# A change to a kernel

A Trainium2 kernel in raw Bass. Each change is traced through the code before it is run; then its result is given, and at the end why.

## The inputs

The reference program's inputs, by name, type and shape:

~~~text
L0_attn_x: float32 [2, 1024, 128]
L0_attn_Wq: float32 [128, 1024]
L0_attn_Wkv: float32 [128, 2048]
L0_attn_Wo: float32 [1024, 128]
L0_attn_bo: float32 [128]
L0_attn_rel_emb: float32 [32, 16]
L0_ffn_gate_w: float32 [8, 128]
L0_ffn_w1: float32 [8, 128, 256]
L0_ffn_w2: float32 [8, 256, 128]
L0_ffn_w3: float32 [8, 128, 256]
L1_attn_ln_gamma: float32 [128]
L1_attn_ln_beta: float32 [128]
L1_attn_light_qkv_w: float32 [128, 1536]
L1_attn_light_out_w: float32 [512, 128]
L1_attn_q_route_tok: float32 [128]
L1_attn_kv_route_tok: float32 [128]
L1_attn_heavy_gamma: float32 [128]
L1_attn_heavy_q_w: float32 [128, 512]
L1_attn_heavy_kv_w: float32 [8, 128, 128]
L1_attn_heavy_null_kv: float32 [2, 8, 64]
L1_attn_heavy_out_w: float32 [512, 128]
L1_attn_null_q_token: float32 [128]
L1_ffn_w_gate: float32 [352, 128]
L1_ffn_w_up: float32 [352, 128]
L1_ffn_w_down: float32 [128, 352]
~~~

## The kernel

This version passes the check below. Parts that the changes do not touch are left out, as marked.

~~~python
import math
from contextlib import ExitStack
import concourse.bass as bass
from concourse import mybir
FP32 = mybir.dt.float32
FP16 = mybir.dt.float16
I32 = mybir.dt.int32
ALU = mybir.AluOpType
ACT = mybir.ActivationFunctionType
AX = mybir.AxisListType
ds = bass.ds
P = 128
BATCH, SEQ, DIM = 2, 1024, 128
TOKENS = BATCH * SEQ
TILES = TOKENS // P
TPB = SEQ // P
BANK = 512
LN_EPS = 1e-5
DH = 64
L0_HEADS, L0_PAIRS = 16, 8
BUCKETS = 32
TABLE_W = (2 * TPB - 1) * P
EXPERTS, HIDDEN = 8, 256
L1_HEADS, L1_PAIRS = 8, 4
WINDOW = 64
MASKED = -1e30
SLOTS = 128
ROPE = DH // 2
class Shared:
    pass
def toeplitz_rows(vec, head):
    row = vec[ds(head, 1), 0:TABLE_W]
    return bass.AP(row.tensor, row.offset, [[1, P], [1, TABLE_W]])
# ... lines 34 to 82 stand in the diff
        std = held.enter_context(nc.sbuf_tensor(f"{name}_std", [P, TILES], FP32))
# ... lines 84 to 124 stand in the diff
                    else:
# ... lines 126 to 137 stand in the diff
    KB = SEQ // P
    UNITS = L0_PAIRS * BATCH
    PER_STEP = 4
    LOOK, RING = 3, 4
    PROJ = 6
    STACK_DMAS = [(h, row, n, src) for h in range(2)
                  for row, n, src in ((0, 0, 0), (1, 0, 1), (0, 1, 2), (1, 1, 2), (0, 2, 3), (1, 2, 3))]
    STACKED = 16 * len(STACK_DMAS)
    sem = nc.alloc_semaphore
    weights_in, tables_in = [sem(f"w_in{i}") for i in range(2)], [sem(f"table_in{i}") for i in range(2)]
# ... lines 148 to 154 left out
    with ExitStack() as held:
        W = held.enter_context(nc.sbuf_tensor("w_qkv", [P, 2, 3, P], FP32))
        table = held.enter_context(nc.sbuf_tensor("bias_table", [P, 2, 2, TABLE_W], FP32))
        parts = held.enter_context(nc.sbuf_tensor("qk_parts", [P, 4, SEQ], FP16))
        stacked = held.enter_context(nc.sbuf_tensor("qk_stacked", [P, 2, 2, 3, SEQ], FP16))
        vT = held.enter_context(nc.sbuf_tensor("vT", [P, BANK], FP32))
        v = held.enter_context(nc.sbuf_tensor("v", [P, 2, KB, P], FP32))
        probs = held.enter_context(nc.sbuf_tensor("probs", [P, RING, SEQ], FP32))
        neg_max = held.enter_context(nc.sbuf_tensor("neg_max", [P, RING], FP32))
        sums = held.enter_context(nc.sbuf_tensor("row_sums", [P, RING], FP32))
        inv = held.enter_context(nc.sbuf_tensor("row_inv", [P, RING], FP32))
        probsT = held.enter_context(nc.sbuf_tensor("probsT", [P, 2, 2, KB, GQ], FP32))
        scores = held.enter_context(nc.psum_tensor("scores", [P, 2, SEQ], FP32))
        turned = held.enter_context(nc.psum_tensor("turned", [P, SEQ], FP32))
        out_ps = held.enter_context(nc.psum_tensor("out_ps", [P, BANK], FP32))
        proj = held.enter_context(nc.psum_tensor("proj", [P, BANK], FP32))
        block = held.enter_context(nc.Block())
# ... lines 172 to 175 left out
        def _(sp):
            def load(pair, parity):
                for n, src in enumerate((Wq[:, ds(pair * P, P)], Wkv[:, ds(pair * P, P)],
                                         Wkv[:, ds(L0_HEADS * DH + pair * P, P)])):
                    sp.dma_start(W[:, parity, n, :], src).then_inc(weights_in[parity], 16)
                for h in range(2):
                    sp.dma_start(table[:, parity, h, :],
                                 toeplitz_rows(S.bias_vec, 2 * pair + h)).then_inc(tables_in[parity], 16)
            def stack(u, b):
                sp.wait_ge(proj_copied, PROJ * u + 4)
                for h, row, n, src in STACK_DMAS:
                    sp.dma_start(stacked[row * DH:(row + 1) * DH, b, h, n, :],
                                 parts[h * DH:(h + 1) * DH, src, :]).then_inc(parts_stacked, 16)
# ... lines 189 to 192 left out
            with sp.Fori(1, L0_PAIRS // 2) as it:
                for parity in range(2):
                    pair = 2 * it + parity
                    stack(BATCH * (pair - 1), 0)
                    sp.wait_ge(biased, (pair - 1) * BATCH * ROWS)
# ... lines 198 to 300 left out
        def _(dve):
            def bias_max(u, parity, r):
# ... lines 303 to 311 left out
                dve.tensor_tensor_reduce(probs[:, r % RING, :], scores[:, r % 2, :], table[:, parity, h, left:left + SEQ],
                                         -1.0, 3e38, ALU.add, ALU.min, neg_max[:, r % RING:r % RING + 1]).then_inc(biased, 1)
            def copy_projection(u, b, n):
# ... lines 315 to 319 left out
                if which < 2:
                    scale = DH ** -0.5 if which == 0 else 1.0
                    dve.tensor_scalar(parts[:, 2 * which, cols], proj[:, :], scale, None, ALU.mult).then_inc(high_ready, 1)
# ... lines 323 to 332 left out
            def invert_sum(u, r):
                R = ROWS * u + r
                dve.wait_ge(exp_done, R + 1)
                dve.reciprocal(inv[:, r % RING:r % RING + 1], sums[:, r % RING:r % RING + 1]).then_inc(sums_inverted, 1)
# ... lines 337 to 389 left out
        def _(pool):
            def scale(u, r):
                pool.wait_ge(sums_inverted, ROWS * u + r + 1)
                pool.tensor_tensor(probs[:, r % RING, :], probs[:, r % RING, :],
                                   inv[:, r % RING:r % RING + 1].broadcast_to([P, SEQ]), ALU.mult).then_inc(probs_scaled, 1)
            for r in range(ROWS):
                scale(0, r)
            with pool.Fori(1, UNITS) as u:
                for r in range(ROWS):
                    scale(u, r)
        @block.scalar
        def _(act):
            def exponent(u, r):
# ... lines 403 to 406 left out
                act.activation(probs[:, r % RING, :], probs[:, r % RING, :], ACT.Exp, bias=neg_max[:, r % RING:r % RING + 1],
                               scale=-1.0, accum_out=sums[:, r % RING:r % RING + 1]).then_inc(exp_done, 1)
            def copy_turned(u, r):
# ... lines 410 to 414 left out
                act.activation(probsT[:, g % 2, h, :, (qt % 2) * P:(qt % 2 + 1) * P],
                               turned[:, :].rearrange("p (a b) -> p a b", b=P), ACT.Copy).then_inc(turned_copied, 1)
# ... lines 417 to 420 left out
                        exponent(u, r + LOOK - 1)
                    elif not last_unit:
                        exponent(u + 1, r + LOOK - 1 - ROWS)
            for r in range(LOOK - 1):
                exponent(0, r)
            unit(0, False)
# ... lines 427 to 462 stand in the diff
    STEPS = EXPERTS * CHUNKS
    sem = nc.alloc_semaphore
    gate_in, logits_ready, logits_copied = sem("gate_in"), sem("logits_ready"), sem("logits_copied")
    chain, shifted, exped, weights_ready = sem("router_chain"), sem("router_shifted"), sem("router_exp"), sem("router_done")
    w_in = [sem(f"expert_in{i}") for i in range(2)]
    hidden_ready, silu_done, gated = sem("hidden_ready"), sem("silu_done"), sem("hidden_gated")
    y_ready, added = sem("expert_out_ready"), sem("expert_added")
    with ExitStack() as held:
        gateT = held.enter_context(nc.sbuf_tensor("gateT", [P, EXPERTS], FP32))
        logits = held.enter_context(nc.sbuf_tensor("logits", [P, TILES, EXPERTS], FP32))
        top = held.enter_context(nc.sbuf_tensor("route_max", [P, TILES], FP32))
# ... lines 474 to 476 left out
        inv = held.enter_context(nc.sbuf_tensor("route_inv", [P, TILES], FP32))
# ... lines 478 to 482 left out
        w2s = held.enter_context(nc.sbuf_tensor("w2s", [P, 2, HALVES, DIM], FP32))
        silu = held.enter_context(nc.sbuf_tensor("silu", [P, HALVES, BANK], FP32))
        hidden = held.enter_context(nc.sbuf_tensor("hidden", [P, 2, HALVES, BANK], FP32))
        logits_ps = held.enter_context(nc.psum_tensor("logits_ps", [P, BANK], FP32))
        hidden_ps = held.enter_context(nc.psum_tensor("hidden_ps", [P, HALVES, 2, BANK], FP32))
        y_ps = held.enter_context(nc.psum_tensor("y_ps", [P, 2, BANK], FP32))
        block = held.enter_context(nc.Block())
        @block.sync
        def _(sp):
            def load(e, parity):
                for n, w in enumerate((w1, w3)):
                    sp.dma_start(w13[:, parity, n, :], w[ds(e, 1), :, :].rearrange("e p n -> p (e n)")).then_inc(w_in[parity], 16)
                sp.dma_start(w2s[:, parity, :, :],
                             w2[ds(e, 1), :, :].rearrange("e (a p) n -> p (e a) n", p=P)).then_inc(w_in[parity], 16)
            sp.dma_start(gateT[:, :], gate_w.rearrange("e d -> d e"), allow_slow_non_contiguous=True).then_inc(gate_in, 16)
            load(0, 0)
            load(1, 1)
            with sp.Fori(0, EXPERTS // 2 - 1) as it:
                for parity in range(2):
                    sp.wait_ge(y_ready, CHUNKS * (2 * it + parity + 1))
                    load(2 * it + 2 + parity, parity)
        @block.tensor
        def _(pe):
# ... lines 506 to 510 left out
            def up(k, j, half):
                parity, c = (j // CHUNKS) % 2, j % CHUNKS
                if c == 0 and half == 0:
                    pe.wait_ge(w_in[parity], 48 * (k // (2 * CHUNKS) + 1))
# ... lines 515 to 520 left out
            def down(k, j):
                parity = (j // CHUNKS) % 2
                pe.wait_ge(gated, HALVES * k + HALVES)
                if not (isinstance(k, int) and k < 2):
                    pe.wait_ge(added, k - 1)
# ... lines 526 to 542 left out
        def _(act):
            act.wait_ge(shifted, 1)
            act.activation(expd[:, :, :], shift[:, :, :], ACT.Exp).then_inc(exped, 1)
            def step(k, half):
                act.wait_ge(hidden_ready, HALVES * k + half + 1)
                if not (isinstance(k, int) and k == 0):
                    act.wait_ge(gated, HALVES * (k - 1) + half + 1)
                act.activation(silu[:, half, :], hidden_ps[:, half, 0, :], ACT.Silu).then_inc(silu_done, 1)
            def steps(k0):
                for j in range(PER_LOOP):
                    for half in range(HALVES):
                        step(k0 + j, half)
            steps(0)
            with act.Fori(1, EXPERTS // 2) as it:
                steps(PER_LOOP * it)
        @block.vector
        def _(dve):
# ... lines 560 to 567 left out
            dve.tensor_tensor(shift[:, :, :], logits[:, :, :], top[:, :, None].broadcast_to([P, TILES, EXPERTS]),
                              ALU.subtract).then_inc(shifted, 1)
# ... lines 570 to 589 left out
            def add(k, j, e):
# ... lines 591 to 609 left out
def window_attention(nc, S, qkv_w):
# ... lines 611 to 614 left out
    KW, PADDED = P + 2 * PAD, SEQ + 2 * PAD
    VB = PADDED // P
    UNITS = L1_PAIRS * BATCH
    LOOK, RING = 3, 4
    PROJ, V_PARTS = 6, 3
    sem = nc.alloc_semaphore
    w_in, projected, proj_copied = sem("lw_in"), sem("l_projected"), sem("l_proj_copied")
# ... lines 622 to 624 left out
    inverted, scaled = sem("l_sums_inverted"), sem("l_probs_scaled")
# ... lines 626 to 629 left out
    with ExitStack() as held:
# ... lines 631 to 640 left out
        sums = held.enter_context(nc.sbuf_tensor("l_sums", [P, RING, 2], FP32))
        inv = held.enter_context(nc.sbuf_tensor("l_inv", [P, RING, 2], FP32))
        probsT = held.enter_context(nc.sbuf_tensor("l_probsT", [P, 2, 2, 2, P], FP32))
        scores = held.enter_context(nc.psum_tensor("l_scores", [P, 2, BANK], FP32))
        turned = held.enter_context(nc.psum_tensor("l_turned_ps", [P, BANK], FP32))
# ... lines 646 to 648 left out
        block = held.enter_context(nc.Block())
# ... lines 650 to 656 left out
        def _(sp):
            def load(pair):
                for n in range(3):
                    sp.dma_start(W[:, n, :], qkv_w[:, ds(n * L1_HEADS * DH + pair * P, P)]).then_inc(w_in, 16)
            load(0)
            sp.wait_ge(projected, BATCH * PROJ)
            load(1)
            sp.wait_ge(R.scored, 1)
            sp.dma_start(S.score_dram.rearrange("r (j c) -> (r j) c", c=R.SUB), R.e[:, :]).then_inc(R.hops, 16)
            sp.wait_ge(R.hops, R.SCORE_OUT)
            sp.dma_start(R.score4[:, :], S.score_dram).then_inc(R.hops, 16)
            sp.dma_start(R.left[:, 0, :], S.score_dram).then_inc(R.hops, 16)
            with sp.Fori(2, L1_PAIRS) as pair:
                sp.wait_ge(projected, BATCH * PROJ * pair)
                load(pair)
        @block.gpsimd
        def _(pool):
# ... lines 674 to 680 left out
            pool.affine_select(out=masks[:, :, :], in_=masks[:, :, :], compare_op=ALU.is_ge, fill=MASKED, base=0,
                               pattern=[[0, 3], [1, KW]], channel_multiplier=-1).then_inc(mask_link, 1)
            pool.wait_ge(mask_link, 1)
            pool.affine_select(out=masks[:, :, :], in_=masks[:, :, :], compare_op=ALU.is_ge, fill=MASKED,
                               base=2 * WINDOW, pattern=[[0, 3], [-1, KW]], channel_multiplier=1).then_inc(mask_link, 1)
# ... lines 686 to 688 left out
            def scale(u, r):
                step = ROWS * u + r
                pool.wait_ge(inverted, step + 1)
                if not zero_or(step - RING + 1):
                    pool.wait_ge(turned_ready, step - RING + 1)
                pool.tensor_tensor(probs_n[:, r % RING, :, :], probs[:, r % RING, :, :],
                                   inv[:, r % RING, :, None].broadcast_to([P, 2, KW]), ALU.mult).then_inc(scaled, 1)
# ... lines 696 to 797 left out
        def _(dve):
# ... lines 799 to 835 left out
            def descend(n):
# ... lines 837 to 840 left out
                if n + 2 < len(R.temps):
                    dve.tensor_scalar(R.relu[:, :], R.s[:, :], R.a[:, :], 0.0, ALU.add, ALU.max)
                    link(dve.scalar_tensor_tensor(R.m[:, :], R.a[:, :], -1.0, R.smax[:, :], ALU.mult, ALU.min))
                    dve.scalar_tensor_tensor(R.w[:, :], R.s[:, :], R.m[:, :], R.relu[:, :], ALU.subtract,
                                             ALU.subtract).then_inc(R.shifted, 1)
                else:
                    dve.tensor_scalar(R.w[:, :], R.s[:, :], R.a[:, :], 0.0, ALU.add, ALU.min).then_inc(R.shifted, 1)
# ... lines 848 to 887 left out
        def _(act):
            def exponent(u, r):
                step = ROWS * u + r
                act.wait_ge(masked, step + 1)
                if not zero_or(step - RING + 1):
                    act.wait_ge(scaled, step - RING + 1)
                    act.wait_ge(inverted, step - RING + 1)
# ... lines 895 to 922 left out
            def exponentials(n):
                act.wait_ge(R.shifted, n + 1)
                if n + 1 < len(R.temps):
                    act.activation(R.e[:, :], R.w[:, :], ACT.Exp, scale=1.0 / R.temps[n], accum_out=R.part[:, :]).then_inc(R.expd, 1)
                else:
                    act.activation(R.e[:, :], R.w[:, :], ACT.Exp, scale=1.0 / R.temps[n]).then_inc(R.scored, 1)
# ... lines 929 to 951 left out
            exponent(0, 1)
            for b in range(BATCH):
                unit(b, b, False, DESCENT[b])
            exponentials(len(R.temps) - 1)
            with act.Fori(1, L1_PAIRS - 1) as pair:
                for b in range(BATCH):
# ... lines 958 to 997 stand in the diff
    LOGK = math.log(SLOTS * 9.0 / 8.0)
    S_OUT, S_IN, SCORE_OUT, SCORE_IN, RANK_OUT, RANK_IN = 16, 48, 64, 96, 112, 144
    def __init__(self, nc, held):
        cur, self.temps = 4.0, []
        for _ in range(20):
            self.temps.append(max(cur, 0.03))
            cur = max(cur * 0.7, 0.03)
        self.temps.append(cur)
        sem = nc.alloc_semaphore
# ... lines 1007 to 1010 left out
        def tensor(name, *shape):
            return held.enter_context(nc.sbuf_tensor(name, list(shape), FP32))
        self.s4, self.s = tensor("s4", self.ROWS, SEQ), tensor("s128", P, self.SUB)
# ... lines 1014 to 1018 left out
        self.score4, self.left = tensor("score4", self.ROWS, SEQ), tensor("left4", self.ROWS, 2, SEQ)
        self.best8 = tensor("best8", self.ROWS, 8)
def add_scaled_log(dve, link, work, dst, value, factor, base):
# ... lines 1022 to 1024 left out
    dve.tensor_scalar(above, m, math.sqrt(2.0), None, ALU.add)
    link(dve.tensor_scalar(below, m, math.sqrt(2.0), 2.0 * factor, ALU.subtract, ALU.mult))
    link(dve.reciprocal(m, above))
    dve.tensor_scalar(k.bitcast(I32), bits, 23, None, ALU.logical_shift_right)
    link(dve.tensor_tensor(v, below, m, ALU.mult))
    dve.tensor_scalar(k, k.bitcast(I32), -126.5, factor * math.log(2.0), ALU.add, ALU.mult)
    link(dve.tensor_tensor(v2, v, v, ALU.mult))
    unit = (2.0 * factor) ** 2
    dve.tensor_tensor(k, k, base, ALU.add)
    link(dve.tensor_scalar(series, v2, 1.0 / (9.0 * unit ** 4), 1.0 / (7.0 * unit ** 3), ALU.mult, ALU.add))
# ... lines 1035 to 1041 stand in the diff
        self.tok_in, self.s_ready, self.s_copied = sem("tok_in"), sem("s_ready"), sem("s_copied")
        self.blocks_ready, self.blocks_copied = sem("blocks_ready"), sem("blocks_copied")
        self.own_link, self.gb_in = sem("own_link"), sem("ln_gb_in")
        self.toks = held.enter_context(nc.sbuf_tensor("toks", [P, 2], FP32))
        self.s_rows = held.enter_context(nc.sbuf_tensor("s_rows", [2, TOKENS], FP32))
        self.s_ps = held.enter_context(nc.psum_tensor("s_ps", [2, 3, BANK], FP32))
        self.blocks_ps = held.enter_context(nc.psum_tensor("blocks_ps", [P, BANK], FP32))
    def sync(self, sp):
        R, S, a = self.S.route, self.S, self.a
        for n, name in enumerate(("L1_attn_q_route_tok", "L1_attn_kv_route_tok")):
            sp.dma_start(self.toks[:, n:n + 1], a[name].rearrange("(p o) -> p o", o=1)).then_inc(self.tok_in, 16)
        for n, name in enumerate(("L1_attn_ln_gamma", "L1_attn_ln_beta")):
            sp.dma_start(self.gb[:, n:n + 1], a[name].rearrange("(p o) -> p o", o=1)).then_inc(self.gb_in, 16)
        sp.wait_ge(self.s_copied, 4)
        sp.dma_start(S.s_dram, self.s_rows[:, :]).then_inc(R.hops, 16)
        sp.wait_ge(R.hops, R.S_OUT)
        sp.dma_start(R.s[:, :], S.s_dram.rearrange("r (j c) -> (r j) c", c=R.SUB)).then_inc(R.hops, 16)
        sp.dma_start(R.s4[:, :], S.s_dram.rearrange("r (b n) -> (r b) n", b=BATCH)).then_inc(R.hops, 16)
    def gpsimd(self, pool):
        R = self.S.route
        pool.memset(R.own4[:, :], 1.0).then_inc(self.own_link, 1)
        pool.wait_ge(self.own_link, 1)
        pool.affine_select(out=R.own4[:, :], in_=R.own4[:, :], compare_op=ALU.is_ge, fill=0.0, base=0,
                           pattern=[[1, P]], channel_multiplier=-R.SUB).then_inc(self.own_link, 1)
        pool.wait_ge(self.own_link, 2)
        pool.affine_select(out=R.own4[:, :], in_=R.own4[:, :], compare_op=ALU.is_ge, fill=0.0, base=R.SUB - 1,
                           pattern=[[-1, P]], channel_multiplier=R.SUB).then_inc(R.own_ready, 1)
    def tensor(self, pe):
        R, S = self.S.route, self.S
        pe.wait_ge(self.tok_in, 32)
        for c in range(4):
            if c == 3:
                pe.wait_ge(self.s_copied, 1)
            pe.matmul(self.s_ps[:, c % 3, :], self.toks[:, :], S.XT[:, c * BANK:(c + 1) * BANK],
                      start=True, stop=True).then_inc(self.s_ready, 1)
        pe.wait_ge(R.own_ready, 1)
        pe.matmul(self.blocks_ps[:, 0:P], R.own4[:, :], R.own4[:, :], start=True, stop=True).then_inc(self.blocks_ready, 1)
    def vector(self, dve):
        R = self.S.route
        for c in range(4):
            dve.wait_ge(self.s_ready, c + 1)
            dve.tensor_copy(self.s_rows[:, c * BANK:(c + 1) * BANK], self.s_ps[:, c % 3, :]).then_inc(self.s_copied, 1)
        dve.wait_ge(self.blocks_ready, 1)
        dve.tensor_copy(R.same_row[:, :], self.blocks_ps[:, 0:P]).then_inc(self.blocks_copied, 1)
    def scalar(self, act):
        act.wait_ge(self.gb_in, 32)
def route_slots(nc, S, a):
    R = S.route
    ROWS = R.ROWS
    sem = nc.alloc_semaphore
    hops, chain, iota_ready, ranked = R.hops, sem("slots_chain"), sem("iota_ready"), sem("ranked")
    columns_ready, places_in = sem("columns_ready"), sem("places_in")
    wo_in, light_ready, light_added = sem("lwo_in"), sem("light_out_ready"), sem("light_added")
    last_left = R.left[:, R.ROUNDS % 2, :]
    with ExitStack() as held:
# ... lines 1097 to 1105 left out
        wo = held.enter_context(nc.sbuf_tensor("lwo", [P, L1_PAIRS, DIM], FP32))
        light_ps = held.enter_context(nc.psum_tensor("light_ps", [P, TILES // 4, BANK], FP32))
        col_ps = held.enter_context(nc.psum_tensor("col_ps", [P, TPB, 2, ROWS], FP32))
        block = held.enter_context(nc.Block())
        @block.sync
        def _(sp):
            sp.dma_start(wo[:, :, :], a["L1_attn_light_out_w"].rearrange("(a p) n -> p a n", p=P)).then_inc(wo_in, 16)
            for b in range(BATCH):
                sp.dma_start(S.src[:, b * TPB:(b + 1) * TPB, DIM:DIM + 2 * ROPE],
                             a["rope_table"].rearrange("(i p) n -> p i n", p=P)).then_inc(places_in, 16)
            sp.wait_ge(ranked, 1)
            sp.dma_start(S.rank_dram, slot4[:, :]).then_inc(hops, 16)
            sp.wait_ge(hops, R.RANK_OUT)
            for b in range(BATCH):
                sp.dma_start(slot_rows[:, b, :], S.rank_dram[b, :].partition_broadcast(P)).then_inc(hops, 16)
            sp.wait_ge(places_in, 32)
        @block.gpsimd
        def _(pool):
            pool.memset(ones4[:, :], 1.0).then_inc(iota_ready, 1)
            pool.iota(number[:, :], pattern=[[1, SLOTS]], base=1, channel_multiplier=0,
                      allow_small_or_imprecise_dtypes=True).then_inc(iota_ready, 1)
            pool.iota(slot_of_p[:, :], pattern=[[1, 1]], base=1, channel_multiplier=1,
                      allow_small_or_imprecise_dtypes=True).then_inc(iota_ready, 1)
        @block.tensor
        def _(pe):
# ... lines 1131 to 1136 left out
            pe.wait_ge(wo_in, 16)
# ... lines 1138 to 1146 left out
        def _(dve):
# ... lines 1148 to 1157 left out
            dve.tensor_tensor(slot4[:, :], place[:, :], chosen[:, :], ALU.mult).then_inc(ranked, 1)
# ... lines 1159 to 1167 left out
            def add_light(g):
                dve.wait_ge(light_ready, g + 1)
                rows = S.X[:, 4 * g:4 * g + 4, :].rearrange("p a b -> p (a b)")
# ... lines 1171 to 1178 left out
def routed_attention(nc, S, a):
# ... lines 1180 to 1183 left out
    sem = nc.alloc_semaphore
    w_in, picked, picked_copied = sem("h_in"), sem("h_picked"), sem("h_picked_copied")
    kvw_turned, kvw_copied, chain, nv_ready = sem("kvw_turned"), sem("kvw_copied"), sem("h_chain"), sem("null_v_ready")
    squared, rooted, normed, xs_turned, xs_copied = sem("h_squared"), sem("h_rooted"), sem("h_normed"), sem("h_xs_turned"), sem("h_xs_copied")
# ... lines 1188 to 1192 left out
    with ExitStack() as held:
# ... lines 1194 to 1196 left out
        wo = held.enter_context(nc.sbuf_tensor("h_wo", [P, L1_PAIRS, DIM], FP32))
        gamma = held.enter_context(nc.sbuf_tensor("h_gamma", [P, 1], FP32))
# ... lines 1199 to 1215 left out
        top = held.enter_context(nc.sbuf_tensor("h_top", [P, L1_HEADS], FP32))
# ... lines 1217 to 1219 left out
        inv = held.enter_context(nc.sbuf_tensor("h_inv", [P, L1_HEADS], FP32))
# ... lines 1221 to 1225 left out
        ps = held.enter_context(nc.psum_tensor("h_ps", [P, 8, BANK], FP32))
        block = held.enter_context(nc.Block())
# ... lines 1228 to 1245 left out
        def _(pool):
            pool.wait_ge(w_in, 176)
            pool.affine_select(out=null_v_diag[:, :, :], in_=null_v[:, None, :].broadcast_to([L1_HEADS, L1_HEADS, DH]),
                               compare_op=ALU.is_equal, fill=0.0, base=0, pattern=[[-1, L1_HEADS], [0, DH]],
                               channel_multiplier=1).then_inc(nv_ready, 1)
        @block.tensor
        def _(pe):
# ... lines 1253 to 1287 left out
            def scores(b):
# ... lines 1289 to 1292 left out
                for n, h in enumerate(ORDER):
                    rows = slice((h % 2) * DH, (h % 2 + 1) * DH)
# ... lines 1295 to 1336 left out
        def _(act):
# ... lines 1338 to 1344 left out
            act.activation(xsT[:, :, :].rearrange("p a b -> p (a b)"), ps[:, 6, :], ACT.Copy,
                           scale=gamma[:, 0:1]).then_inc(xs_copied, 1)
# ... lines 1347 to 1455 left out
def fp4_scale_and_round(dve, link, first_wait, work, src):
    top, inv, y, expo, scale, magic, rounded = work
    shape = [src.shape[0], src.shape[1], 16]
    link(dve.tensor_reduce(top, src, AX.X, ALU.max, apply_absolute_value=True))
# ... lines 1460 to 1467 left out
def fp4_ffn(nc, S, w_gate, w_up, w_down, out):
# ... lines 1469 to 1473 left out
    GT = 2
    GROUPS, GC = TILES // GT, GT * P
    HALF = TILES // 2 * DIM
    X0, GATE_UP, DOWN, X1, JOBS = range(5)
    LINKS = 7
    sem = nc.alloc_semaphore
    w_in, chain, rounded_ready, unshifted, rounded_done = sem("f_in"), sem("f_chain"), sem("f_rounded"), sem("f_unshifted"), sem("f_job_done")
    w_turned, w_copied, x_turned, x_copied = sem("f_w_turned"), sem("f_w_copied"), sem("f_x_turned"), sem("f_x_copied")
    picked, up_ready, silu_done, gated = sem("f_x_picked"), sem("f_up"), sem("f_silu"), sem("f_gated")
    h_turned, h_copied, y_ready, added, stored = sem("f_h_turned"), sem("f_h_copied"), sem("f_y"), sem("f_added"), sem("stored")
    with ExitStack() as held:
# ... lines 1485 to 1492 left out
        scale = held.enter_context(nc.sbuf_tensor("f_scale", [P, 2, HALF // 16], FP32))
        magic = held.enter_context(nc.sbuf_tensor("f_magic", [P, 2, HALF], FP32))
        rounded = held.enter_context(nc.sbuf_tensor("f_rounded_y", [P, 2, HALF], FP32))
# ... lines 1496 to 1503 left out
        h_ps = held.enter_context(nc.psum_tensor("f_h_ps", [P, GT, BANK], FP32))
        y_ps = held.enter_context(nc.psum_tensor("f_y_ps", [P, 2, BANK], FP32))
        block = held.enter_context(nc.Block())
# ... lines 1507 to 1518 left out
        def _(sp):
            for n, w in enumerate((w_gate, w_up)):
                sp.dma_start(wraw[:, n, :, :], w.rearrange("(m p) d -> p m d", p=WROWS)).then_inc(w_in, 16)
            sp.dma_start(wdraw[:, :], w_down).then_inc(w_in, 16)
            for part in range(4):
                n = TILES // 4
                sp.wait_ge(added, n // GT * (part + 1))
                b, lo = part // 2, part % 2 * n * P
                sp.dma_start(out[b, lo:lo + n * P, :].rearrange("(i p) d -> p i d", p=P),
                             S.X[:, part * n:(part + 1) * n, :]).then_inc(stored, 16)
            sp.wait_ge(stored, 64)
# ... lines 1530 to 1592 left out
        def _(act):
# ... lines 1594 to 1609 left out
            for m, (lo, rows) in enumerate(HB):
                act.activation(wdT[0:rows, m, :], up_ps[0:rows, 0, 1, m * P:(m + 1) * P], ACT.Copy).then_inc(w_copied, 1)
# ... lines 1612 to 1641 left out
        def _(pool):
            def finish(j, rows, cols, ring, dst):
                top, inv, y, expo, scales, shift, value = work(rows, cols, ring)
                pool.wait_ge(rounded_ready, j + 1)
                pool.tensor_tensor(value, value, shift, ALU.subtract).then_inc(unshifted, 1)
                pool.wait_ge(unshifted, j + 1)
                pool.tensor_tensor(blocks(dst), value, scales[:, :, None].broadcast_to([rows, cols // 16, 16]),
                                   ALU.mult).then_inc(rounded_done, 1)
# ... lines 1650 to 1661 left out
        def _(dve):
            def begin(j, rows, cols, ring, src):
# ... lines 1664 to 1671 left out
                fp4_scale_and_round(dve, link, first_wait, work(rows, cols, ring), blocks(src)).then_inc(rounded_ready, 1)
                assert step[0] == LINKS
            def group(g, ring):
                dve.wait_ge(silu_done, g + 1)
                dve.tensor_tensor(h[:, :, :], silu[:, :, :], up_ps[:, 1, :, 0:INNER], ALU.mult).then_inc(gated, 1)
                dve.wait_ge(gated, g + 1)
                begin(g + JOBS, P, GT * INNER, ring, h[:, :, :].rearrange("p a b -> p (a b)"))
            def add(g, ring):
                dve.wait_ge(y_ready, g + 1)
                rows = S.X[:, ds(g * GT, GT), :].rearrange("p t n -> p (t n)")
                dve.tensor_tensor(rows, rows, y_ps[:, ring, 0:GC], ALU.add).then_inc(added, 1)
            for j, (src, dst) in BEFORE.items():
                if j == GATE_UP:
                    dve.wait_ge(w_in, 48)
                begin(j, src.shape[0], src.shape[1], j % 2, src)
            for g in range(2):
                group(g, g)
            with dve.Fori(1, GROUPS // 2) as it:
                for ring in range(2):
                    group(2 * it + ring, ring)
                    add(2 * it + ring - 2, ring)
            for g in range(GROUPS - 2, GROUPS):
                add(g, g % 2)
GATHER_W = DIM + 2 * ROPE + 2
# ... lines 1696 to 1706 stand in the diff
          nc.sbuf_tensor("gathered_from", [P, TILES, GATHER_W], FP32) as S.src,
          nc.sbuf_tensor("slotT", [P, BATCH, SEQ], FP32) as S.slotT,
          nc.sbuf_tensor("heavy", [P, BATCH, DIM], FP32) as S.heavy,
          nc.sbuf_tensor("unchosen", [4, SEQ], FP32) as S.unchosen,
          ExitStack() as held):
        S.XN = S.src[:, :, 0:DIM]
        normalize(nc, S, "ln2", S.XT)
        S.route = Route(nc, held)
        with nc.sbuf_tensor("XLT", [P, TOKENS], FP32) as S.XLT:
            with (nc.sbuf_tensor("XL", [P, TILES, DIM], FP32) as XL,
                  nc.sbuf_tensor("ln_gb", [P, 2], FP32) as gb):
                normalize(nc, S, "ln_light", S.XLT, gamma=gb[:, 0:1], beta=gb[:, 1:2], src=S.XN, dst=XL,
                          beside=lambda stack: RouteScores(nc, S, a, gb, stack))
            window_attention(nc, S, a["L1_attn_light_qkv_w"])
# ... lines 1721 to 1730 stand in the diff
    S.XT = nc.alloc_sbuf_tensor("XT", [P, TOKENS], FP32)
    S.ident = nc.alloc_sbuf_tensor("ident", [P, P], FP32)
    S.s_dram = nc.dram_tensor("s_dram", [2, TOKENS], FP32, kind="Internal").ap()
    S.score_dram = nc.dram_tensor("score_dram", [4, SEQ], FP32, kind="Internal").ap()
    S.rank_dram = nc.dram_tensor("rank_dram", [4, SEQ], FP32, kind="Internal").ap()
    S.bias_vec = nc.dram_tensor("bias_vec", [L0_HEADS, 2 * SEQ], FP32, kind="Internal").ap()
# ... lines 1737 to 1743 stand in the diff
    firsts = [0, 1, 2, 3, 4, 5, 6, 7, 8, 12, 16, 23, 32, 46, 64, 91]
    rel = SEQ - 1 - np.arange(2 * SEQ)
    bucket = np.searchsorted(np.array(firsts), np.abs(rel), side="right") - 1 + (rel > 0) * (BUCKETS // 2)
    return (bucket[None, :] == np.arange(BUCKETS)[:, None]).astype(np.float32)
def rope_table(np):
    inv_freq = (1.0 / 10000.0 ** (np.arange(0, DH, 2, dtype=np.float32) / DH)).astype(np.float32)
    angle = np.arange(SEQ, dtype=np.float32)[:, None] * inv_freq[None]
    return np.concatenate([np.cos(angle), np.sin(angle)], axis=1).astype(np.float32)
def host_arrays(np):
    return {"bucket_onehot": bucket_rows(np), "rope_table": rope_table(np)}
def kernel(**inputs):
# ... lines 1755 to 1761 left out
    out = nc.dram_tensor("out", [BATCH, SEQ, DIM], FP32, kind="ExternalOutput").ap()
    program(nc, args, out)
    return run_bass_kernel_spmd(nc, [arrays], core_ids=[0]).results[0]["out"]
~~~

## The check

Each version is built for the chip and then run in the instruction-level simulator with its race detector on. The run must end, and the outputs must be finite and agree with the reference within bounds. A version can fail by a data race, a semaphore race, a deadlock, NaN or inf, wrong values, a read of memory that it has not written, or a refusal by the build. The simulator fills memory that was never written with NaN and refuses most reads of bytes that still belong to an earlier tile.

## Change 1, to the kernel above

~~~diff
--- before.py
+++ after.py
@@ -34,49 +34,65 @@
 def backwards(tensor, last, n):
     ap = tensor[:, last:last + 1]
     return bass.AP(ap.tensor, ap.offset, [ap.ap[0], [-1, n]])
-def constants(nc, S, x, rel_emb, bucket_onehot):
-    got_x, got_emb = nc.alloc_semaphore("x_loaded"), nc.alloc_semaphore("emb_loaded")
-    ident_ready, vec_ready = nc.alloc_semaphore("ident_ready"), nc.alloc_semaphore("bias_row_ready")
-    vec_copied, vec_stored = nc.alloc_semaphore("bias_row_copied"), nc.alloc_semaphore("bias_row_stored")
-    with ExitStack() as held:
-        emb = held.enter_context(nc.sbuf_tensor("emb", [BUCKETS, L0_HEADS], FP32))
-        onehot = held.enter_context(nc.sbuf_tensor("onehot", [BUCKETS, 2 * SEQ], FP32))
-        bias_row = held.enter_context(nc.sbuf_tensor("bias_row", [L0_HEADS, 2 * SEQ], FP32))
-        bias_ps = held.enter_context(nc.psum_tensor("bias_row_ps", [L0_HEADS, 4, BANK], FP32))
-        block = held.enter_context(nc.Block())
-        @block.sync
-        def _(sp):
-            sp.dma_start(onehot[:, :], bucket_onehot).then_inc(got_emb, 16)
-            sp.dma_start(emb[:, :], rel_emb).then_inc(got_emb, 16)
-            sp.dma_start(S.X[:, :, :], x.rearrange("b (i p) d -> p (b i) d", p=P)).then_inc(got_x, 16)
-            sp.wait_ge(vec_copied, 4)
-            sp.dma_start(S.bias_vec, bias_row[:, :]).then_inc(vec_stored, 16)
-            sp.wait_ge(vec_stored, 16)
-            sp.wait_ge(got_x, 16)
-        @block.gpsimd
-        def _(pool):
-            pool.memset(S.ident[:, :], 0.0).then_inc(ident_ready, 1)
-            pool.wait_ge(ident_ready, 1)
-            pool.affine_select(out=S.ident[:, :], in_=S.ident[:, :], compare_op=ALU.not_equal, fill=1.0,
-                               base=0, pattern=[[-1, P]], channel_multiplier=1).then_inc(ident_ready, 1)
-        @block.tensor
-        def _(pe):
-            pe.wait_ge(got_emb, 32)
-            for c in range(4):
-                pe.matmul(bias_ps[:, c, :], emb[:, :], onehot[:, c * BANK:(c + 1) * BANK],
-                          start=True, stop=True).then_inc(vec_ready, 1)
-        @block.vector
-        def _(dve):
-            for c in range(4):
-                dve.wait_ge(vec_ready, c + 1)
-                dve.tensor_copy(bias_row[:, c * BANK:(c + 1) * BANK], bias_ps[:, c, :]).then_inc(vec_copied, 1)
+class Beside:
+    def sync(self, sp):
+        pass
+    def gpsimd(self, pool):
+        pass
+    def tensor(self, pe):
+        pass
+    def scalar(self, act):
+        pass
+    def before_group(self, dve, g):
+        pass
+    def vector(self, dve):
+        pass
+class Constants(Beside):
+    def __init__(self, nc, S, held, x, rel_emb, bucket_onehot):
+        self.S, self.x, self.rel_emb, self.bucket_onehot = S, x, rel_emb, bucket_onehot
+        sem = nc.alloc_semaphore
+        self.got_x = [sem(f"x_loaded{b}") for b in range(BATCH)]
+        self.got_emb, self.ident_zeroed, self.ident_ready = sem("emb_loaded"), sem("ident_zeroed"), sem("ident_ready")
+        self.vec_ready, self.vec_copied, self.vec_stored = sem("bias_row_ready"), sem("bias_row_copied"), sem("bias_row_stored")
+        self.emb = held.enter_context(nc.sbuf_tensor("emb", [BUCKETS, L0_HEADS], FP32))
+        self.onehot = held.enter_context(nc.sbuf_tensor("onehot", [BUCKETS, 2 * SEQ], FP32))
+        self.bias_row = held.enter_context(nc.sbuf_tensor("bias_row", [L0_HEADS, 2 * SEQ], FP32))
+        self.bias_ps = held.enter_context(nc.psum_tensor("bias_row_ps", [L0_HEADS, 4, BANK], FP32))
+    def sync(self, sp):
+        for b in range(BATCH):
+            sp.dma_start(self.S.X[:, b * TPB:(b + 1) * TPB, :],
+                         self.x[b, :, :].rearrange("(i p) d -> p i d", p=P)).then_inc(self.got_x[b], 16)
+        sp.dma_start(self.onehot[:, :], self.bucket_onehot).then_inc(self.got_emb, 16)
+        sp.dma_start(self.emb[:, :], self.rel_emb).then_inc(self.got_emb, 16)
+        sp.wait_ge(self.vec_copied, 4)
+        sp.dma_start(self.S.bias_vec, self.bias_row[:, :]).then_inc(self.vec_stored, 16)
+        sp.wait_ge(self.vec_stored, 16)
+    def gpsimd(self, pool):
+        ident = self.S.ident
+        pool.memset(ident[:, :], 0.0).then_inc(self.ident_zeroed, 1)
+        pool.wait_ge(self.ident_zeroed, 1)
+        pool.affine_select(out=ident[:, :], in_=ident[:, :], compare_op=ALU.not_equal, fill=1.0,
+                           base=0, pattern=[[-1, P]], channel_multiplier=1).then_inc(self.ident_ready, 1)
+    def tensor(self, pe):
+        pe.wait_ge(self.got_emb, 32)
+        for c in range(4):
+            pe.matmul(self.bias_ps[:, c, :], self.emb[:, :], self.onehot[:, c * BANK:(c + 1) * BANK],
+                      start=True, stop=True).then_inc(self.vec_ready, 1)
+        pe.wait_ge(self.ident_ready, 1)
+    def before_group(self, dve, g):
+        dve.wait_ge(self.got_x[4 * g // TPB], 16)
+    def vector(self, dve):
+        for c in range(4):
+            dve.wait_ge(self.vec_ready, c + 1)
+            dve.tensor_copy(self.bias_row[:, c * BANK:(c + 1) * BANK], self.bias_ps[:, c, :]).then_inc(self.vec_copied, 1)
 def normalize(nc, S, name, out_T=None, gamma=None, beta=None, src=None, dst=None, beside=None):
     src = S.X if src is None else src
     dst = S.XN if dst is None else dst
     stats_done, aggregated, eps_added, rooted, inverted, normed, turned, copied = S.norm_sems
     calls, turned_calls = S.norm_calls
     S.norm_calls = (calls + 1, turned_calls + (out_T is not None))
-    groups = TILES // 4
+    PER = 4
+    groups = TILES // PER
     with ExitStack() as held:
         st = held.enter_context(nc.sbuf_tensor(f"{name}_st", [P, TILES, 6], FP32))
         mv = held.enter_context(nc.sbuf_tensor(f"{name}_mv", [P, TILES, 2], FP32))
@@ -84,41 +100,50 @@
         var = held.enter_context(nc.sbuf_tensor(f"{name}_var", [P, TILES], FP32))
         rstd = held.enter_context(nc.sbuf_tensor(f"{name}_rstd", [P, TILES], FP32))
         ps = held.enter_context(nc.psum_tensor(f"{name}_ps", [P, 4, BANK], FP32))
-        other = beside(held) if beside is not None else None
+        other = beside(held) if beside is not None else Beside()
         block = held.enter_context(nc.Block())
-        if other is not None:
-            @block.sync
-            def _(sp):
-                other.sync(sp)
-            @block.gpsimd
-            def _(pool):
-                other.gpsimd(pool)
+        @block.sync
+        def _(sp):
+            other.sync(sp)
+        @block.gpsimd
+        def _(pool):
+            other.gpsimd(pool)
         @block.vector
         def _(dve):
-            for i in range(TILES):
-                dve.bn_stats(st[:, i, :], src[:, i, :]).then_inc(stats_done, 1)
-            for i in range(TILES):
-                dve.wait_ge(stats_done, TILES * calls + i + 1)
-                dve.bn_aggr(mv[:, i, :], st[:, i, :]).then_inc(aggregated, 1)
-            dve.wait_ge(aggregated, TILES * (calls + 1))
-            dve.tensor_scalar(var[:, :], mv[:, :, 1], LN_EPS, None, ALU.add).then_inc(eps_added, 1)
-            if other is not None:
-                other.vector(dve)
-            dve.wait_ge(rooted, calls + 1)
-            dve.reciprocal(rstd[:, :], std[:, :]).then_inc(inverted, 1)
-            dve.wait_ge(inverted, calls + 1)
-            for i in range(TILES):
-                dve.tensor_scalar(dst[:, i, :], src[:, i, :], mv[:, i, 0:1], rstd[:, i:i + 1],
-                                  ALU.subtract, ALU.mult).then_inc(normed, 1)
+            def statistics(g):
+                other.before_group(dve, g)
+                for i in range(PER * g, PER * g + PER):
+                    dve.bn_stats(st[:, i, :], src[:, i, :]).then_inc(stats_done, 1)
+                for i in range(PER * g, PER * g + PER):
+                    dve.wait_ge(stats_done, TILES * calls + i + 1)
+                    dve.bn_aggr(mv[:, i, :], st[:, i, :]).then_inc(aggregated, 1)
+                dve.wait_ge(aggregated, TILES * calls + PER * g + PER)
+                tiles = slice(PER * g, PER * g + PER)
+                dve.tensor_scalar(var[:, tiles], mv[:, tiles, 1], LN_EPS, None, ALU.add).then_inc(eps_added, 1)
+            def scale(g):
+                tiles = slice(PER * g, PER * g + PER)
+                dve.wait_ge(rooted, groups * calls + g + 1)
+                dve.reciprocal(rstd[:, tiles], std[:, tiles]).then_inc(inverted, 1)
+                dve.wait_ge(inverted, groups * calls + g + 1)
+                for i in range(PER * g, PER * g + PER):
+                    dve.tensor_scalar(dst[:, i, :], src[:, i, :], mv[:, i, 0:1], rstd[:, i:i + 1],
+                                      ALU.subtract, ALU.mult).then_inc(normed, 1)
+            statistics(0)
+            for g in range(1, groups):
+                statistics(g)
+                scale(g - 1)
+            other.vector(dve)
+            scale(groups - 1)
         @block.scalar
         def _(act):
-            act.wait_ge(eps_added, calls + 1)
-            act.activation(std[:, :], var[:, :], ACT.Sqrt).then_inc(rooted, 1)
-            if other is not None:
-                other.scalar(act)
+            for g in range(groups):
+                tiles = slice(PER * g, PER * g + PER)
+                act.wait_ge(eps_added, groups * calls + g + 1)
+                act.activation(std[:, tiles], var[:, tiles], ACT.Sqrt).then_inc(rooted, 1)
+            other.scalar(act)
             if out_T is not None:
                 for g in range(groups):
-                    act.wait_ge(turned, TILES * turned_calls + 4 * (g + 1))
+                    act.wait_ge(turned, TILES * turned_calls + PER * (g + 1))
                     cols = out_T[:, g * BANK:(g + 1) * BANK]
                     if gamma is None:
                         act.activation(cols, ps[:, g, :], ACT.Copy).then_inc(copied, 1)
@@ -126,12 +151,11 @@
                         act.activation(cols, ps[:, g, :], ACT.Identity, bias=beta, scale=gamma).then_inc(copied, 1)
         @block.tensor
         def _(pe):
-            if other is not None:
-                other.tensor(pe)
+            other.tensor(pe)
             if out_T is not None:
                 for i in range(TILES):
                     pe.wait_ge(normed, TILES * calls + i + 1)
-                    pe.transpose(ps[:, i // 4, (i % 4) * P:(i % 4 + 1) * P], dst[:, i, :],
+                    pe.transpose(ps[:, i // PER, (i % PER) * P:(i % PER + 1) * P], dst[:, i, :],
                                  S.ident[:, :]).then_inc(turned, 1)
 def bias_attention(nc, S, Wq, Wkv):
     ROWS, GROUPS, GQ = 16, 4, 2 * P
@@ -427,36 +451,35 @@
             with act.Fori(1, UNITS - 1) as u:
                 unit(u, False)
             unit(UNITS - 1, True)
-def project_out(nc, S, Wo, bo):
-    sem = nc.alloc_semaphore
-    wo_in, out_ready, added, bo_added = sem("wo_in"), sem("l0_out_ready"), sem("l0_added"), sem("bo_added")
-    with ExitStack() as held:
-        wo = held.enter_context(nc.sbuf_tensor("wo", [P, L0_PAIRS, DIM], FP32))
-        bo_rows = held.enter_context(nc.sbuf_tensor("bo_rows", [P, DIM], FP32))
-        ps = held.enter_context(nc.psum_tensor("l0_out", [P, 4, BANK], FP32))
-        block = held.enter_context(nc.Block())
-        @block.sync
-        def _(sp):
-            sp.dma_start(wo[:, :, :], Wo.rearrange("(a p) n -> p a n", p=P)).then_inc(wo_in, 16)
-            sp.dma_start(bo_rows[:, :], bo.partition_broadcast(P)).then_inc(wo_in, 16)
-        @block.tensor
-        def _(pe):
-            pe.wait_ge(wo_in, 32)
-            for i in range(TILES):
-                for pair in range(L0_PAIRS):
-                    last = pe.matmul(ps[:, i // 4, (i % 4) * P:(i % 4 + 1) * P], S.OT[:, pair, i * P:(i + 1) * P],
-                                     wo[:, pair, :], start=pair == 0, stop=pair == L0_PAIRS - 1)
-                last.then_inc(out_ready, 1)
-        @block.vector
-        def _(dve):
-            dve.wait_ge(wo_in, 32)
-            dve.tensor_tensor(S.X[:, :, :], S.X[:, :, :], bo_rows[:, None, :].broadcast_to([P, TILES, DIM]),
-                              ALU.add).then_inc(bo_added, 1)
-            dve.wait_ge(bo_added, 1)
-            for g in range(TILES // 4):
-                dve.wait_ge(out_ready, 4 * g + 4)
-                rows = S.X[:, 4 * g:4 * g + 4, :].rearrange("p a b -> p (a b)")
-                dve.tensor_tensor(rows, rows, ps[:, g, :], ALU.add).then_inc(added, 1)
+class ProjectOut(Beside):
+    def __init__(self, nc, S, held, Wo, bo):
+        self.S, self.Wo, self.bo = S, Wo, bo
+        sem = nc.alloc_semaphore
+        self.wo_in, self.out_ready, self.added, self.bo_added = sem("wo_in"), sem("l0_out_ready"), sem("l0_added"), sem("bo_added")
+        self.wo = held.enter_context(nc.sbuf_tensor("wo", [P, L0_PAIRS, DIM], FP32))
+        self.bo_rows = held.enter_context(nc.sbuf_tensor("bo_rows", [P, DIM], FP32))
+        self.ps = held.enter_context(nc.psum_tensor("l0_out", [P, 4, BANK], FP32))
+    def sync(self, sp):
+        sp.dma_start(self.wo[:, :, :], self.Wo.rearrange("(a p) n -> p a n", p=P)).then_inc(self.wo_in, 16)
+        sp.dma_start(self.bo_rows[:, :], self.bo.partition_broadcast(P)).then_inc(self.wo_in, 16)
+    def tensor(self, pe):
+        pe.wait_ge(self.wo_in, 32)
+        for i in range(TILES):
+            for pair in range(L0_PAIRS):
+                last = pe.matmul(self.ps[:, i // 4, (i % 4) * P:(i % 4 + 1) * P], self.S.OT[:, pair, i * P:(i + 1) * P],
+                                 self.wo[:, pair, :], start=pair == 0, stop=pair == L0_PAIRS - 1)
+            last.then_inc(self.out_ready, 1)
+    def before_group(self, dve, g):
+        X = self.S.X
+        if g == 0:
+            dve.wait_ge(self.wo_in, 32)
+            dve.tensor_tensor(X[:, :, :], X[:, :, :], self.bo_rows[:, None, :].broadcast_to([P, TILES, DIM]),
+                              ALU.add).then_inc(self.bo_added, 1)
+            dve.wait_ge(self.bo_added, 1)
+        dve.wait_ge(self.out_ready, 4 * g + 4)
+        rows = X[:, 4 * g:4 * g + 4, :].rearrange("p a b -> p (a b)")
+        dve.tensor_tensor(rows, rows, self.ps[:, g, :], ALU.add).then_inc(self.added, 1)
+        dve.wait_ge(self.added, g + 1)
 def experts(nc, S, gate_w, w1, w2, w3):
     CHUNKS, HALVES = TOKENS // BANK, HIDDEN // P
     PER_LOOP = 2 * CHUNKS
@@ -958,40 +981,35 @@
                     unit(2 * pair + b, b, False)
             for b in range(BATCH):
                 unit(UNITS - 2 + b, b, b == 1)
-def combine(nc, S, null_tok):
-    sem = nc.alloc_semaphore
-    w_in, out_ready, added = sem("c_in"), sem("c_out_ready"), sem("c_added")
-    null_ready = sem("null_rows_ready")
-    with ExitStack() as held:
-        null_row = held.enter_context(nc.sbuf_tensor("null_row", [4, DIM], FP32))
-        null_rows = held.enter_context(nc.sbuf_tensor("null_rows", [4, BATCH, DIM], FP32))
-        ps = held.enter_context(nc.psum_tensor("c_ps", [P, 4, BANK], FP32))
-        block = held.enter_context(nc.Block())
-        @block.sync
-        def _(sp):
-            sp.dma_start(null_row[:, :], null_tok.partition_broadcast(4)).then_inc(w_in, 16)
-        @block.gpsimd
-        def _(pool):
-            pool.wait_ge(w_in, 16)
-            pool.affine_select(out=null_rows[:, :, :], in_=null_row[:, None, :].broadcast_to([4, BATCH, DIM]),
-                               compare_op=ALU.is_equal, fill=0.0, base=0, pattern=[[-1, BATCH], [0, DIM]],
-                               channel_multiplier=1).then_inc(null_ready, 1)
-        @block.tensor
-        def _(pe):
-            pe.wait_ge(w_in, 16)
-            pe.wait_ge(null_ready, 1)
-            for i in range(TILES):
-                b, t = i // TPB, i % TPB
-                dst = ps[:, i // 4, (i % 4) * P:(i % 4 + 1) * P]
-                pe.matmul(dst, S.slotT[:, b, t * P:(t + 1) * P], S.heavy[:, b, :], start=True, stop=False)
-                pe.matmul(dst, S.unchosen[:, t * P:(t + 1) * P], null_rows[:, b, :], start=False,
-                          stop=True).then_inc(out_ready, 1)
-        @block.vector
-        def _(dve):
-            for g in range(TILES // 4):
-                dve.wait_ge(out_ready, 4 * g + 4)
-                rows = S.X[:, 4 * g:4 * g + 4, :].rearrange("p a b -> p (a b)")
-                dve.tensor_tensor(rows, rows, ps[:, g, :], ALU.add).then_inc(added, 1)
+class Combine(Beside):
+    def __init__(self, nc, S, held, null_tok):
+        self.S, self.null_tok = S, null_tok
+        sem = nc.alloc_semaphore
+        self.null_in, self.null_ready, self.out_ready, self.added = sem("null_in"), sem("null_rows_ready"), sem("c_out_ready"), sem("c_added")
+        self.null_row = held.enter_context(nc.sbuf_tensor("null_row", [4, DIM], FP32))
+        self.null_rows = held.enter_context(nc.sbuf_tensor("null_rows", [4, BATCH, DIM], FP32))
+        self.ps = held.enter_context(nc.psum_tensor("c_ps", [P, 4, BANK], FP32))
+    def sync(self, sp):
+        sp.dma_start(self.null_row[:, :], self.null_tok.partition_broadcast(4)).then_inc(self.null_in, 16)
+    def gpsimd(self, pool):
+        pool.wait_ge(self.null_in, 16)
+        pool.affine_select(out=self.null_rows[:, :, :], in_=self.null_row[:, None, :].broadcast_to([4, BATCH, DIM]),
+                           compare_op=ALU.is_equal, fill=0.0, base=0, pattern=[[-1, BATCH], [0, DIM]],
+                           channel_multiplier=1).then_inc(self.null_ready, 1)
+    def tensor(self, pe):
+        S = self.S
+        pe.wait_ge(self.null_ready, 1)
+        for i in range(TILES):
+            b, t = i // TPB, i % TPB
+            dst = self.ps[:, i // 4, (i % 4) * P:(i % 4 + 1) * P]
+            pe.matmul(dst, S.slotT[:, b, t * P:(t + 1) * P], S.heavy[:, b, :], start=True, stop=False)
+            pe.matmul(dst, S.unchosen[:, t * P:(t + 1) * P], self.null_rows[:, b, :], start=False,
+                      stop=True).then_inc(self.out_ready, 1)
+    def before_group(self, dve, g):
+        dve.wait_ge(self.out_ready, 4 * g + 4)
+        rows = self.S.X[:, 4 * g:4 * g + 4, :].rearrange("p a b -> p (a b)")
+        dve.tensor_tensor(rows, rows, self.ps[:, g, :], ALU.add).then_inc(self.added, 1)
+        dve.wait_ge(self.added, g + 1)
 class Route:
     ROWS, SUB = 4, 32
     ROUNDS = SLOTS // 8
@@ -1035,7 +1053,7 @@
     for n in (5, 3, 1):
         link(dve.tensor_scalar(series, series, v2, 1.0 / (n * unit ** ((n - 1) // 2)), ALU.mult, ALU.add))
     link(dve.scalar_tensor_tensor(dst, series, v, k, ALU.mult, ALU.add))
-class RouteScores:
+class RouteScores(Beside):
     def __init__(self, nc, S, a, gb, held):
         self.S, self.a, self.gb = S, a, gb
         sem = nc.alloc_semaphore
@@ -1696,11 +1714,12 @@
 def layer0(nc, S, a):
     with nc.sbuf_tensor("OT", [P, L0_PAIRS, TOKENS], FP32) as S.OT:
         with nc.sbuf_tensor("XN0", [P, TILES, DIM], FP32) as S.XN:
-            normalize(nc, S, "ln0", S.XT)
+            normalize(nc, S, "ln0", S.XT, beside=lambda stack: Constants(
+                nc, S, stack, a["L0_attn_x"], a["L0_attn_rel_emb"], a["bucket_onehot"]))
         bias_attention(nc, S, a["L0_attn_Wq"], a["L0_attn_Wkv"])
-        project_out(nc, S, a["L0_attn_Wo"], a["L0_attn_bo"])
-    with nc.sbuf_tensor("XN1", [P, TILES, DIM], FP32) as S.XN:
-        normalize(nc, S, "ln1", S.XT)
+        with nc.sbuf_tensor("XN1", [P, TILES, DIM], FP32) as S.XN:
+            normalize(nc, S, "ln1", S.XT, beside=lambda stack: ProjectOut(
+                nc, S, stack, a["L0_attn_Wo"], a["L0_attn_bo"]))
     experts(nc, S, a["L0_ffn_gate_w"], a["L0_ffn_w1"], a["L0_ffn_w2"], a["L0_ffn_w3"])
 def layer1(nc, S, a, out):
     with (nc.sbuf_tensor("OTL", [P, L1_PAIRS, TOKENS], FP32) as S.OTL,
@@ -1721,10 +1740,9 @@
         with nc.sbuf_tensor("picks", [P, 4, TPB, SLOTS], FP32) as S.picks:
             route_slots(nc, S, a)
             routed_attention(nc, S, a)
-        combine(nc, S, a["L1_attn_null_q_token"])
-    with nc.sbuf_tensor("XN3", [P, TILES, DIM], FP32) as S.XN:
-        normalize(nc, S, "ln3")
-        fp4_ffn(nc, S, a["L1_ffn_w_gate"], a["L1_ffn_w_up"], a["L1_ffn_w_down"], out)
+        S.XN = S.XT[:, :].rearrange("p (i d) -> p i d", d=DIM)
+        normalize(nc, S, "ln3", beside=lambda stack: Combine(nc, S, stack, a["L1_attn_null_q_token"]))
+    fp4_ffn(nc, S, a["L1_ffn_w_gate"], a["L1_ffn_w_up"], a["L1_ffn_w_down"], out)
 def program(nc, a, out):
     S = Shared()
     S.X = nc.alloc_sbuf_tensor("X", [P, TILES, DIM], FP32)
@@ -1737,7 +1755,6 @@
     S.norm_sems = [nc.alloc_semaphore(f"norm_{n}") for n in
                    ("stats", "aggregated", "eps_added", "rooted", "inverted", "normed", "turned", "copied")]
     S.norm_calls = (0, 0)
-    constants(nc, S, a["L0_attn_x"], a["L0_attn_rel_emb"], a["bucket_onehot"])
     layer0(nc, S, a)
     layer1(nc, S, a, out)
 def bucket_rows(np):
~~~

### Trace

1. The hunks in diff order.
- `constants` becomes `Beside` and `Constants`. X arrives in two DMAs on `x_loaded0/1`, and `ident_zeroed` is split from `ident_ready`.
- `normalize` works in groups of 4 tiles through `statistics(g)` and `scale(g)`. `eps_added`, `rooted` and `inverted` now count `groups` per call.
- The sync and gpsimd blocks are always emitted, and PE calls `other.tensor` unconditionally.
- `project_out` becomes `ProjectOut`, beside ln1, with PSUM `l0_out`.
- `combine` becomes `Combine`, beside ln3, with PSUM `c_ps`.
- `RouteScores` inherits from `Beside`.
- `layer0` nests these. `layer1` sets `S.XN` to a view of `S.XT` and moves `fp4_ffn` outside the `with`.
- `program` drops the separate `constants` call.

2. Does PSUM still fit now that two phases share one scope? `ps` is [P, 4, 512] fp32, which is 4 banks. `bias_row_ps` is 4 banks, `l0_out` 4 and `c_ps` 4, so each scope reaches 8 of 8. `RouteScores` adds 3 for `s_ps` and 1 for `blocks_ps`, also 8. Everything fits exactly.

3. X in ln0. `before_group` waits `self.got_x[4 * g // TPB]` for 16, with TPB = 8. g=0 and g=1 give index 0 (tiles 0-7), while g=2 and g=3 give index 1 (tiles 8-15). Each semaphore carries one DMA, so 16 means all of it has landed, which is the Trainium skill's rule in "DMA: Bandwidth & Descriptors". One semaphore shared by both would have been ambiguous; two are not. `got_emb` carries two DMAs but is awaited at their full sum, 32.

4. The old block ended with `sp.wait_ge(got_x, 16)`, now gone. DVE waits for both halves inside ln0's block, so later blocks inherit the order. `vec_stored` is still awaited by SP before the block ends, and that covers the later read of `bias_vec`. The bias row needs all four `vec_copied` increments before its store.

5. Ident. The memset increments `ident_zeroed`, Pool waits for it, and `affine_select` increments `ident_ready`. PE executes `pe.wait_ge(self.ident_ready, 1)` at the end of `other.tensor`, before the first transpose. Could the memset alone satisfy this wait? It could not, since only the select increments that semaphore. Later calls read ident in later blocks.

6. Normalize counts, with groups = 4.
- Call 0, g=0: `stats_done` waits are 1..4, `aggregated` reaches 4 and is awaited at 4. `eps_added` becomes 1, ACT waits 1, `rooted` becomes 1 and `scale(0)` waits 1.
- Call 2, g=1: the `stats_done` waits are 32+5..32+8, and 32+8 increments have been issued. `aggregated` is awaited at 40, `eps_added` at 8+1+1 = 10, `rooted` at 10 and `inverted` at 10.
- Call 4, g=3: `aggregated` is 64+16 = 80 and `rooted` is 16+4 = 20.

Each of the five calls adds exactly 16 to `stats_done`, `aggregated` and `normed`, and 4 to the three group semaphores. Each semaphore has one incrementing engine. `turned` and `copied` keep their counts, with `TILES * turned_calls` advancing only when `out_T` exists.

7. Could grouped slices race? While DVE writes `var[:, 4:8]`, ACT may read `var[:, 0:4]` and write `std[:, 0:4]`; the bytes are disjoint. `rstd` for group g is written once and awaited through `inverted` before being used as a pointer scalar. `mv` is awaited through `aggregated`. The Trainium skill's "VectorE: DVE Perf Modes" warns that a DRAIN does not protect a same-engine read after write, and every such pair here has a wait.

8. Cycles between engines in ln0. DVE runs statistics 0..3 and scales 0..2, which need only X and ACT's Sqrt. ACT issues all four Sqrts before `other.scalar` and before the copies, so it never waits for `turned` with a Sqrt owed. `other.vector` needs `vec_ready`, from PE after `got_emb` only. PE's transposes follow; those of group 3 wait for `scale(3)`, which is behind `other.vector`, already served. No cycle exists. In ln_light, PE needs `s_copied` >= 1 before matmul c=3, and DVE reaches that copy after scales that do not need PE. ACT's `gb_in` wait precedes its use of gamma.

9. ProjectOut in ln1. DVE waits `wo_in` 32, adds the bias over all X and waits `bo_added` 1. For each g it waits `out_ready` 4g+4, adds bank g, and waits `added` g+1 before `bn_stats` reads those rows. At g=1 the wait is for 8, when PE may be writing tile 8, in bank 2, so bank 1 is free; at g=3 it is 16. PE finishes all projections before its first transpose, and needs nothing from DVE for them. `ps` of ln1 is separate from `l0_out`. `scale(g-1)` reads group g-1 of X while no other engine writes it. ACT writes XT while PE reads OT and XN: different tensors. OT stays alive around XN1.

10. Is the added live SBUF a concern in ln1? OT is 64 KiB, X, XT and XN1 are 8 KiB each, and wo is 4 KiB; growth is small. ln0 adds onehot and bias_row, 8 KiB each, beside the 64 KiB OT, also well clear.

11. Combine in ln3. PE dropped its own `w_in` wait, but `null_rows` is ready only after Pool waited for `null_in`. PE reads `null_rows`, not `null_row`, so `null_ready` suffices. `S.slotT`, `S.heavy` and `S.unchosen` are still inside layer1's `with`. Each output tile does start=True then start=False back to back, so another tile's bit clearing cannot hit an open group. DVE waits `added` g+1 before statistics; that closes the read after write that merging the phases introduces. Its tensor_tensor has one PSUM input, which is legal.

12. `S.XN` as a view of XT: [128, 2048] seen as [128, 16, 128], same 8 KiB. Who else uses XT then? ln3 passes no `out_T`, and Combine does not read XT. The last printed reader is `RouteScores.tensor`, blocks earlier. XT is allocated in `program`, so the view outlives the `with`, and `S.src` may be released. DVE writes all 16 tiles through `dst` before `fp4_ffn` runs.

13. Does `fp4_ffn` itself use `S.XT` as scratch for the turned x? The deciding lines are left out, and no printed line of it names XT. That remains unsettled, with no printed conflict.

14. Forecast. No fault is found in printed lines. The riskiest new access is `bn_stats` reading rows just updated from `c_ps` or `l0_out`, closed by `dve.wait_ge(self.added, g + 1)`. The remaining doubt is the XT alias inside the unprinted part of `fp4_ffn`. The version is expected to pass.

Verdict before the run: it passes the check (chance of passing: 87 in 100).

### Result

The version passed the check.

## Why change 1 passed

A near version failed with a semaphore race:

~~~text
SemaphoreRace: DVE (I-69) waits for semaphore $108 x_loaded >= 16, which can be met by SP (I-52) (incremented it to 16) and also by SP (I-53) (incremented it to 32): on hardware the wait may pass after either.
~~~

From that version to this one:

~~~diff
--- before.py
+++ after.py
@@ -52,5 +52,6 @@
         self.S, self.x, self.rel_emb, self.bucket_onehot = S, x, rel_emb, bucket_onehot
         sem = nc.alloc_semaphore
-        self.got_x, self.got_emb, self.ident_zeroed, self.ident_ready = sem("x_loaded"), sem("emb_loaded"), sem("ident_zeroed"), sem("ident_ready")
+        self.got_x = [sem(f"x_loaded{b}") for b in range(BATCH)]
+        self.got_emb, self.ident_zeroed, self.ident_ready = sem("emb_loaded"), sem("ident_zeroed"), sem("ident_ready")
         self.vec_ready, self.vec_copied, self.vec_stored = sem("bias_row_ready"), sem("bias_row_copied"), sem("bias_row_stored")
         self.emb = held.enter_context(nc.sbuf_tensor("emb", [BUCKETS, L0_HEADS], FP32))
@@ -61,5 +62,5 @@
         for b in range(BATCH):
             sp.dma_start(self.S.X[:, b * TPB:(b + 1) * TPB, :],
-                         self.x[b, :, :].rearrange("(i p) d -> p i d", p=P)).then_inc(self.got_x, 16)
+                         self.x[b, :, :].rearrange("(i p) d -> p i d", p=P)).then_inc(self.got_x[b], 16)
         sp.dma_start(self.onehot[:, :], self.bucket_onehot).then_inc(self.got_emb, 16)
         sp.dma_start(self.emb[:, :], self.rel_emb).then_inc(self.got_emb, 16)
@@ -80,5 +81,5 @@
         pe.wait_ge(self.ident_ready, 1)
     def before_group(self, dve, g):
-        dve.wait_ge(self.got_x, 32 if g >= 2 else 16)
+        dve.wait_ge(self.got_x[4 * g // TPB], 16)
     def vector(self, dve):
         for c in range(4):
~~~

The place most easily broken is the start of ln0. Statistics now begin on the first half of X while the second half may still be landing, because `sync` issues two DMAs without a wait between them.

What keeps this right is `self.got_x = [sem(f"x_loaded{b}") for b in range(BATCH)]`, with `.then_inc(self.got_x[b], 16)` and `dve.wait_ge(self.got_x[4 * g // TPB], 16)`. Groups 0 and 1 wait for the first half, groups 2 and 3 for the second. Each semaphore reaches 16 from one DMA only.

The near version put both DMAs on one `x_loaded` and waited for `32 if g >= 2 else 16`. The message names that: DVE (I-69) waits for 16, which SP (I-52) or SP (I-53) can meet. The 32 wait was sound, since it needs both. The rule is in the message and in the Trainium skill's "DMA: Bandwidth & Descriptors": increments of two DMAs in flight can together fill the count before the earlier has landed, so each in-flight buffer that is awaited alone needs its own semaphore. By that page the shared wait could let `bn_stats` read stale rows on a chip (not run).

The other new close reads, of X after the `l0_out` and `c_ps` adds, are held by `dve.wait_ge(self.added, g + 1)`.

The trace in hindsight. The forecast was right. Step 3 decided it: it computed the indices 0, 0, 1, 1, saw one DMA per semaphore, and said that one shared semaphore would be ambiguous, which is the near version's fault. It also rightly passed `got_emb`, awaited at its full sum of 32.

The counts recompute: 40 and 10 at call 2, g=1; 80 and 20 at call 4, g=3; 8 PSUM banks in each merged scope named.



Step 13 rested on left-out lines of `fp4_ffn`. The pass settles that doubt for this check only, as it does the unprinted readers of XT behind step 12; neither is shown on a chip.

To carry over. When one load is split into DMAs in flight together so that work can start on the first part, check that each wait for a part is on a semaphore that only that part's DMA increments, or is for the full sum of all of them.
